# A change to a kernel

A Trainium2 kernel in Tile for eight cores. Each change is traced through the code before it is run; then its result is given, and at the end why.

## The inputs

From the reference program:

~~~python
kernel_name = 'mk_seq_preln_d1_jaxref_r8_d4a0fb'
~~~

The reference program's inputs, by name, type and shape, before any split over the cores:

~~~text
L0_attn_x: bfloat16 [2, 1024, 128]
L0_attn_Wq: bfloat16 [512, 128]
L0_attn_Wk: bfloat16 [512, 128]
L0_attn_Wv: bfloat16 [1024, 128]
L0_attn_Wg: bfloat16 [1024, 128]
L0_attn_Wo: bfloat16 [128, 1024]
L0_attn_gn_weight: bfloat16 [1024]
L0_attn_gn_bias: bfloat16 [1024]
L0_ffn_centroids: bfloat16 [8, 128]
L0_ffn_ln_g: bfloat16 [8, 128]
L0_ffn_ln_b: bfloat16 [8, 128]
L0_ffn_W1: bfloat16 [8, 128, 512]
L0_ffn_b1: bfloat16 [8, 512]
L0_ffn_W2: bfloat16 [8, 512, 128]
L0_ffn_b2: bfloat16 [8, 128]
~~~

## The kernel

This version passes the check below. Lines that stand in the diff are not repeated here, as marked.

~~~python
import numpy as np
import ml_dtypes
import concourse.bass as bass
import concourse.tile as tile
from concourse import mybir
from concourse.kernels.custom_comms.operand import get_peer_info
from concourse.libnrt import PhysicalAddress, ArmIdentity
BF = mybir.dt.bfloat16
F32 = mybir.dt.float32
ALU = mybir.AluOpType
ACT = mybir.ActivationFunctionType
AX = mybir.AxisListType
GROUPS = [list(range(8))]
EPS = 1e-5
NH, HD, VD, TL = 8, 64, 128, 256
def input_shard_spec():
    return {"L0_attn_x": ("core_a", ("core_b", "hbm"), None)}
def _consts():
    bf = ml_dtypes.bfloat16
    ident = np.eye(128, dtype=np.float32)
    cen = ident - 1.0 / 128
# ... lines 22 to 27 stand in the diff
    for r in range(8):
        for c in range(2):
            t = 256 * (r % 4) + c * 128 + s
            ang = t[:, None] * inv[None, :]
            for qk in range(2):
                g = gam[None, :] ** (t[:, None] * (1.0 if qk else -1.0))
                if qk:
                    g = g * HD**-0.5
# ... lines 36 to 48 stand in the diff
    sb = es.enter_context(tc.tile_pool(name="sb", bufs=1))
    wk = es.enter_context(tc.tile_pool(name="wk", bufs=3))
    pt = es.enter_context(tc.tile_pool(name="pt", bufs=3, space=bass.MemoryType.PSUM))
    po = es.enter_context(tc.tile_pool(name="po", bufs=4, space=bass.MemoryType.PSUM))
    pp = es.enter_context(tc.tile_pool(name="pp", bufs=1, space=bass.MemoryType.PSUM))
    def psum(shape, dt=F32, name="b"):
# ... lines 55 to 61 stand in the diff
    cb = sb.tile([128, 384], BF, name="cb_s")
    Y.dma_start(out=cb[:], in_=cb_d[:, :])
    ident, cen, mask = cb[:, 0:128], cb[:, 128:256], cb[:, 256:384]
    def wload(key, n, eng):
        w = sb.tile([128, n, 128], BF, name="w_" + key)
        eng.dma_start(out=w[:], in_=ins["L0_attn_" + key].rearrange("(p n) h -> p n h", n=n))
        return w
# ... lines 69 to 102 stand in the diff
    V.memset(rcv[:], 0.0)
    eps = sb.tile([128, 1], F32, name="eps")
    V.memset(eps[:], EPS)
    ones = sb.tile([128, 1], BF, name="ones")
    G.memset(ones[:], 1.0)
    mhalf = sb.tile([128, 2], F32, name="mhalf")
    G.memset(mhalf[:], -0.5)
    iota8 = sb.tile([8, 1], F32, name="iota8")
    G.iota(iota8[:], pattern=[[0, 1]], base=0, channel_multiplier=1, allow_small_or_imprecise_dtypes=True)
    P = pp.tile([128, 512], F32, name="P")
# ... lines 113 to 133 stand in the diff
    def ev_w(p, n, name, eng):
        t = sb.tile([128, n * 128], BF, name=name)
        pv = p[:].rearrange("h (n p) -> h p n", n=n)
# ... lines 137 to 144 stand in the diff
    wvT = sb.tile([128, 1024], BF, name="wvT")
    def tr_v(j):
        p = psum([128, 512])
        for i in range(4):
            T.matmul(p[:, i * 128 : i * 128 + 128], wv_n[:, j * 4 + i, :], cen, start=True, stop=True)
# ... lines 150 to 171 stand in the diff
        b = wk.tile([128, 8, 2, 32], BF, name="rb")
# ... lines 173 to 197 stand in the diff
    def state(dst, c, first):
        for pr in range(4):
            for hp in range(2):
                h = pr * 2 + hp
                T.matmul(
                    dst[64 * hp : 64 * hp + 64, pr, :],
                    kr[c][:, h * 64 : h * 64 + 64],
                    v[c][:, h * 128 : h * 128 + 128],
                    start=(first and pr == 0), stop=True, skip_group_check=True,
                )
# ... lines 208 to 263 stand in the diff
    sg = sb.tile([128, 4, 2, 256], BF, name="sg")
    def gate(j):
        p = psum([128, 2, 256])
# ... lines 267 to 286 stand in the diff
            for hp in range(2):
                T.matmul(
                    sp[c, hp][:, pr, :],
                    kT[64 * hp : 64 * hp + 64, pr, c * 128 : c * 128 + 128],
# ... lines 291 to 297 stand in the diff
        sm[c, hp] = m
    def mask_s(c, hp):
        m0 = sb.tile([128, 4, 128], BF, name=f"sr{c}{hp}")
        S.copy(m0[:], sp[c, hp][:])
# ... lines 302 to 344 stand in the diff
                for j in (j0, j1):
                    h = BANKS[j][i]
                    lo = 64 * (h % 2)
                    if part == 0:
                        T.matmul(
                            oT[j][:, i, :], sinv[lo : lo + 64, h // 2, :], qT[lo : lo + 64, h // 2, :],
                            start=(i == 0), stop=False, skip_group_check=True,
                        )
                    else:
                        T.matmul(
                            oT[j][:, i, 128:256], s0[lo : lo + 64, h // 2, :], qT[lo : lo + 64, h // 2, 128:256],
                            start=False, stop=False, skip_group_check=True,
                        )
    def local(j):
        for i, h in enumerate(BANKS[j]):
            for c in range(2):
                T.matmul(
                    oT[j][:, i, c * 128 : c * 128 + 128],
                    v[c][:, h * 128 : h * 128 + 128],
                    sm[c, h % 2][:, h // 2, :],
                    start=False, stop=True, skip_group_check=True,
                )
    def evac(j):
# ... lines 368 to 373 stand in the diff
                T.matmul(
# ... lines 375 to 494 stand in the diff
        hT = wk.tile([128, 4, 256], BF, name="hT")
        ps2 = []
        for f2 in range(2):
            p = psumo([128, 2, 256])
            ps2.append(p)
# ... lines 500 to 579 stand in the diff
    if not _BY_LOGICAL:
        for k in range(128):
            a = ArmIdentity(k, n=128)
            _BY_LOGICAL[a.logical] = a.pa
    return _BY_LOGICAL[logical]
~~~

## The check

Each version is built for the chip and then run in the instruction-level simulator with its race detector on. The run must end, and the outputs must be finite and agree with the reference within bounds. A version can fail by a data race, a semaphore race, a deadlock, NaN or inf, wrong values, a read of memory that it has not written, or a refusal by the build. The simulator fills memory that was never written with NaN and refuses most reads of bytes that still belong to an earlier tile. Tile gives a tile its slot at its first write; tiles of one tag take their slots in the order in which the code first writes them, while other ready work may be reordered; a deadlock over slots is found when the kernel is built.

## Change 1, to the kernel above

~~~diff
--- before.py
+++ after.py
@@ -22,6 +22,11 @@
     s = np.arange(128)
     mask = (s[None, :] >= s[:, None]).astype(np.float32)
     cb = np.concatenate([ident, cen, mask], axis=1).astype(bf)
+    perm = np.zeros((128, 2, 2, 128), np.float32)
+    for c in range(2):
+        for t in range(128):
+            perm[t, c, t % 2, 64 * c + t // 2] = 1.0
+    perm = perm.reshape(128, 512).astype(bf)
     gam = 1.0 - np.exp2(-5.0 - np.arange(NH))
     inv = 1.0 / 10000.0 ** (np.arange(0, HD, 2) / HD)
     tab = np.zeros((8, 128, 2, 2, 2, NH, 32), np.float64)
@@ -36,13 +41,14 @@
                 tab[r, :, qk, c, 0] = g[:, :, None] * np.cos(ang)[:, None, :]
                 tab[r, :, qk, c, 1] = g[:, :, None] * np.sin(ang)[:, None, :]
     tab = tab.reshape(8, 128, 2, 1024).astype(np.float32).astype(bf)
-    return cb, tab
+    return cb, tab, perm
 def kernel(tc, ins, outs):
     nc = tc.nc
     V, S, G, T, Y = nc.vector, nc.scalar, nc.gpsimd, nc.tensor, nc.sync
-    cb_np, tab_np = _consts()
+    cb_np, tab_np, perm_np = _consts()
     cb_d = nc.inline_tensor(cb_np, name="cb")
     tab_d = nc.inline_tensor(tab_np, name="tab")
+    perm_d = nc.inline_tensor(perm_np, name="perm")
     out = outs[0]
     from contextlib import ExitStack
     es = ExitStack()
@@ -55,7 +61,7 @@
         return pt.tile(shape, dt, name=name, tag="b")
     def psumo(shape, dt=F32, name="o"):
         return po.tile(shape, dt, name=name, tag="o")
-    order = es.enter_context(tc.manual_schedule())
+    es.enter_context(tc.manual_schedule())
     S.preload_act_table(ACT.Silu)
     x = sb.tile([128, 2, 128], BF, name="x")
     Y.dma_start(out=x[:], in_=ins["L0_attn_x"][0].rearrange("(c p) h -> p c h", p=128))
@@ -69,34 +75,34 @@
     wk_n = wload("Wk", 4, Y)
     wv_n = sb.tile([128, 8, 128], BF, name="w_Wv")
     wv_v = ins["L0_attn_Wv"].rearrange("(n p) h -> p n h", p=128)
-    S.dma_start(out=wv_n[:, 0:4], in_=wv_v[:, 0:4])
+    Y.dma_start(out=wv_n[:, 0:4], in_=wv_v[:, 0:4])
     tab = sb.tile([128, 2, 2, 2, 8, 32], BF, name="tab_s")
     tabf = tab[:].rearrange("p q c s h f -> p q (c s h f)")
-    pid = Y.partition_id()
-    Y.dma_start(out=tabf[:, 0], in_=tab_d[bass.ds(pid, 1), :, 0, :].rearrange("r p f -> (r p) f"))
-    S.dma_start(out=wv_n[:, 4:8], in_=wv_v[:, 4:8])
+    pid = S.partition_id()
+    S.dma_start(out=tabf[:, 0], in_=tab_d[bass.ds(pid, 1), :, 0, :].rearrange("r p f -> (r p) f"))
+    Y.dma_start(out=wv_n[:, 4:8], in_=wv_v[:, 4:8])
+    wo_n = sb.tile([128, 1024], BF, name="wo_n")
+    Y.dma_start(out=wo_n[:], in_=ins["L0_attn_Wo"][:, :])
     wq_n = wload("Wq", 4, Y)
-    Y.dma_start(out=tabf[:, 1], in_=tab_d[bass.ds(pid, 1), :, 1, :].rearrange("r p f -> (r p) f"))
-    wg_n = wload("Wg", 8, Y)
-    small = sb.tile([8, 5, 128], BF, name="small")
+    S.dma_start(out=tabf[:, 1], in_=tab_d[bass.ds(pid, 1), :, 1, :].rearrange("r p f -> (r p) f"))
+    gw_b = sb.tile([128, 1024], BF, name="gw_b")
+    gb_b = sb.tile([128, 1024], BF, name="gb_b")
+    def bload(t, key):
+        Y.dma_start(out=t[:], in_=ins[key].rearrange("(o c) -> o c", o=1).broadcast_to([128, 1024]))
+    bload(gw_b, "L0_attn_gn_weight")
+    small = sb.tile([8, 3, 128], BF, name="small")
     b1n = sb.tile([8, 512], BF, name="b1n")
     b2n = sb.tile([8, 128], BF, name="b2n")
-    wo_n = sb.tile([128, 1024], BF, name="wo_n")
-    Y.dma_start(out=small[:, 0], in_=ins["L0_attn_gn_weight"].rearrange("(h v) -> h v", h=8))
-    Y.dma_start(out=small[:, 1], in_=ins["L0_attn_gn_bias"].rearrange("(h v) -> h v", h=8))
-    Y.dma_start(out=small[:, 4], in_=ins["L0_ffn_centroids"][:, :])
-    Y.dma_start(out=wo_n[:], in_=ins["L0_attn_Wo"][:, :])
-    Y.dma_start(out=small[:, 2], in_=ins["L0_ffn_ln_g"][:, :])
-    Y.dma_start(out=small[:, 3], in_=ins["L0_ffn_ln_b"][:, :])
+    Y.dma_start(out=small[:, 0], in_=ins["L0_ffn_centroids"][:, :])
+    wg_n = wload("Wg", 8, Y)
+    Y.dma_start(out=small[:, 1], in_=ins["L0_ffn_ln_g"][:, :])
+    Y.dma_start(out=small[:, 2], in_=ins["L0_ffn_ln_b"][:, :])
     Y.dma_start(out=b1n[:], in_=ins["L0_ffn_b1"][:, :])
     Y.dma_start(out=b2n[:], in_=ins["L0_ffn_b2"][:, :])
+    bload(gb_b, "L0_attn_gn_bias")
     w1 = sb.tile([128, 8, 512], BF, name="w1")
     w2 = sb.tile([128, 8, 4, 128], BF, name="w2")
-    for g in range(2):
-        Y.dma_start(out=w1[:, g * 4 : g * 4 + 4], in_=ins["L0_ffn_W1"][g * 4 : g * 4 + 4].rearrange("e d f -> d e f"))
-        Y.dma_start(
-            out=w2[:, g * 4 : g * 4 + 4], in_=ins["L0_ffn_W2"][g * 4 : g * 4 + 4].rearrange("e (p j) d -> p e j d", j=4)
-        )
+    perm = sb.tile([128, 2, 2, 128], BF, name="perm_s")
     warm = sb.tile([128, 512], BF, name="warm")
     V.memset(warm[:], 0.0)
     rcv = sb.tile([128, 3, 512], BF, name="rcv")
@@ -113,21 +119,28 @@
     def spin(n, cols=512):
         for _ in range(n):
             T.matmul(P[:, 0:cols], warm[:, 0:128], warm[:, 0:cols], start=True, stop=True)
-    spin(6)
+    spin(7)
+    cx = ExitStack()
+    cc = cx.enter_context(
+        tc.collective(replica_groups=GROUPS, sems=1, shared_outs=[rcv[:]], alternate_barrier_sems=True)
+    )
     st = sb.tile([128, 2, 6], F32, name="st")
     mv = sb.tile([128, 2, 2], F32, name="mv")
     rs = sb.tile([128, 2], F32, name="rs")
+    xc = sb.tile([128, 2, 128], BF, name="xc")
     xh = sb.tile([128, 2, 128], BF, name="xh")
     for c in range(2):
         V.bn_stats(st[:, c, :], x[:, c, :])
     for c in range(2):
         V.bn_aggr(mv[:, c, :], st[:, c, :])
+    for c in range(2):
+        V.tensor_scalar(xc[:, c, :], x[:, c, :], mv[:, c, 0:1], None, ALU.subtract)
     V.tensor_scalar(rs[:], mv[:, :, 1], EPS, None, ALU.add)
     G.tensor_tensor(rs[:], rs[:], mhalf[:], ALU.pow)
-    for c in range(2):
-        V.tensor_scalar(xh[:, c, :], x[:, c, :], mv[:, c, 0:1], rs[:, c : c + 1], ALU.subtract, ALU.mult)
-    def tr_w(w, n):
-        p = psum([128, n * 128], BF)
+    gat = sb.tile([128, 8, 256], BF, name="gat")
+    G.memset(gat[:], 0.0)
+    def tr_w(w, n, pool):
+        p = pool([128, n * 128], BF)
         for i in range(n):
             T.transpose(p[:, i * 128 : i * 128 + 128], w[:, i, :], ident)
         return p
@@ -137,8 +150,11 @@
         tv = t[:].rearrange("h (p n) -> h p n", n=n)
         (S.copy if eng is S else V.tensor_copy)(tv, pv)
         return t
-    wk_p = tr_w(wk_n, 4)
+    wk_p = tr_w(wk_n, 4, psum)
     wkT = ev_w(wk_p, 4, "wkT", S)
+    xc_p = psumo([128, 256], BF, name="xc_p")
+    for c in range(2):
+        T.transpose(xc_p[:, c * 128 : c * 128 + 128], xc[:, c, :], ident)
     xr_p = psum([128, 256], BF)
     for c in range(2):
         T.transpose(xr_p[:, c * 128 : c * 128 + 128], x[:, c, :], ident)
@@ -150,22 +166,19 @@
         return p
     wv0_p = tr_v(0)
     S.copy(wvT[:, 0:512], wv0_p[:])
-    xT_p = psumo([128, 256], BF, name="xT_p")
-    for c in range(2):
-        T.transpose(xT_p[:, c * 128 : c * 128 + 128], xh[:, c, :], ident)
+    xcT = sb.tile([128, 256], BF, name="xcT")
+    V.tensor_copy(xcT[:], xc_p[:])
     xrT = sb.tile([128, 256], BF, name="xrT")
     V.tensor_copy(xrT[:], xr_p[:])
-    xT = sb.tile([128, 256], BF, name="xT")
-    V.tensor_copy(xT[:], xT_p[:])
-    wv1_p = tr_v(1)
-    V.tensor_copy(wvT[:, 512:1024], wv1_p[:])
+    for c in range(2):
+        V.tensor_scalar(xh[:, c, :], xc[:, c, :], rs[:, c : c + 1], None, ALU.mult)
     def proj(wT, c, pool):
         p = pool([128, 512])
-        T.matmul(p[:], xT[:, c * 128 : c * 128 + 128], wT, start=True, stop=True)
+        T.matmul(p[:], xcT[:, c * 128 : c * 128 + 128], wT, start=True, stop=True)
         return p
-    def raw_of(p, eng=S):
+    def raw_of(p, c):
         raw = wk.tile([128, 8, 2, 32], BF, name="raw")
-        S.copy(raw[:].rearrange("p h t f -> p (h t f)"), p[:])
+        S.activation(raw[:].rearrange("p h t f -> p (h t f)"), p[:], ACT.Copy, scale=rs[:, c : c + 1])
         return raw
     def rot_mul(raw, idx, c):
         a = wk.tile([128, 8, 2, 32], BF, name="ra")
@@ -173,25 +186,35 @@
         V.tensor_mul(a[:], raw[:], tab[:, idx, c, 0].unsqueeze(2).broadcast_to([128, 8, 2, 32]))
         V.tensor_mul(b[:], raw[:], tab[:, idx, c, 1].unsqueeze(2).broadcast_to([128, 8, 2, 32]))
         return a, b
-    def rot_add(ab, nm, engs):
+    def rot_add(ab, nm):
         a, b = ab
         o = sb.tile([128, 8, 2, 32], BF, name=nm)
-        engs[0].tensor_sub(o[:, :, 0, :], a[:, :, 0, :], b[:, :, 1, :])
-        engs[1].tensor_add(o[:, :, 1, :], a[:, :, 1, :], b[:, :, 0, :])
+        V.tensor_sub(o[:, :, 0, :], a[:, :, 0, :], b[:, :, 1, :])
+        V.tensor_add(o[:, :, 1, :], a[:, :, 1, :], b[:, :, 0, :])
         return o[:].rearrange("p h t f -> p (h t f)")
     k_p = [proj(wkT[:], c, psumo) for c in range(2)]
-    kraw = [raw_of(k_p[0]), raw_of(k_p[1])]
+    kraw = [raw_of(k_p[c], c) for c in range(2)]
     v = [sb.tile([128, 1024], BF, name=f"v{c}") for c in range(2)]
-    for c in range(2):
-        for j in range(2):
-            p = proj(wvT[:, j * 512 : j * 512 + 512], c, psum)
-            S.copy(v[c][:, j * 512 : j * 512 + 512], p[:])
-    wq_p = tr_w(wq_n, 4)
+    def vproj(c, j):
+        p = proj(wvT[:, j * 512 : j * 512 + 512], c, psum)
+        S.activation(v[c][:, j * 512 : j * 512 + 512], p[:], ACT.Copy, scale=rs[:, c : c + 1])
+    xh_p = psumo([128, 256], BF, name="xh_p")
+    for c in range(2):
+        T.transpose(xh_p[:, c * 128 : c * 128 + 128], xh[:, c, :], ident)
+    xT = sb.tile([128, 256], BF, name="xT")
+    V.tensor_copy(xT[:], xh_p[:])
+    vproj(0, 0)
+    wv1_p = tr_v(1)
+    vproj(1, 0)
     kr = []
     ab = rot_mul(kraw[0], 0, 0)
-    kr.append(rot_add(ab, "kr0", (V, G)))
+    V.tensor_copy(wvT[:, 512:1024], wv1_p[:])
+    kr.append(rot_add(ab, "kr0"))
     ab = rot_mul(kraw[1], 0, 1)
-    kr.append(rot_add(ab, "kr1", (V, G)))
+    kr.append(rot_add(ab, "kr1"))
+    vproj(0, 1)
+    vproj(1, 1)
+    wq_p = tr_w(wq_n, 4, psumo)
     wqT = ev_w(wq_p, 4, "wqT", V)
     A0 = psumo([128, 4, 128], name="A0")
     A = psumo([128, 4, 128], name="A")
@@ -208,56 +231,75 @@
     def tp(src, c, p):
         for i in range(4):
             T.transpose(p[:, i, c * 128 : c * 128 + 128], src[c][:, i * 128 : i * 128 + 128], ident)
+    kT_p = psum([128, 4, 256], BF)
+    tp(kr, 0, kT_p)
+    tp(kr, 1, kT_p)
     state(A0, 0, True)
     state(A, 0, True)
-    kT_p = psum([128, 4, 256], BF)
-    tp(kr, 0, kT_p)
     state(A, 1, False)
-    tp(kr, 1, kT_p)
     snd = sb.tile([128, 512], BF, name="snd")
     S.copy(snd[:], A[:].rearrange("p a b -> p (a b)"))
+    S.copy(w1[:, 0, 0:1], snd[:, 0:1])
+    kT = sb.tile([128, 4, 256], BF, name="kT")
+    V.tensor_copy(kT[:], kT_p[:])
+    for g in range(2):
+        Y.dma_start(out=w1[:, g * 4 : g * 4 + 4], in_=ins["L0_ffn_W1"][g * 4 : g * 4 + 4].rearrange("e d f -> d e f"))
+    for g in range(2):
+        Y.dma_start(
+            out=w2[:, g * 4 : g * 4 + 4], in_=ins["L0_ffn_W2"][g * 4 : g * 4 + 4].rearrange("e (p j) d -> p e j d", j=4)
+        )
+    Y.dma_start(out=perm[:].rearrange("p c a q -> p (c a q)"), in_=perm_d[:, :])
+    woWn = sb.tile([128, 1024], BF, name="woWn")
+    woBn = sb.tile([128, 1024], BF, name="woBn")
+    RI = sb.tile([128, 136], BF, name="RI")
+    idf = sb.tile([128, 128], F32, name="idf")
+    G.tensor_mul(woWn[:], wo_n[:], gw_b[:])
+    (sem,) = cc.sems
+    for arm in tc.SwitchCoreId([mybir.EngineType.Pool], n=128):
+        me = arm.logical % 8
+        base = arm.logical - me
+        r = me % 4
+        for d in range(3):
+            if r + d + 1 < 4:
+                info = get_peer_info(arm.pa, _pa_of(arm, base + me + d + 1))
+                cc.remote_dma(
+                    rcv[:, d, :], snd[:], remote_sem=sem, pid=info.peer_pid,
+                    routing_id=info.peer_routing_id, dma_engine_mask=info.peer_dma_mask,
+                )
+        if r == 3:
+            cc.wait_entry_barrier(synchronizes=[rcv[:]])
+        n = sum(bin(get_peer_info(_pa_of(arm, base + me - d - 1), arm.pa).peer_dma_mask).count("1") for d in range(r))
+        if n:
+            cc.wait_inc(sem, n, acquire=[rcv[:]])
+    cx.close()
+    cc = cx.enter_context(
+        tc.collective(replica_groups=GROUPS, sems=1, shared_outs=[gat[:]], alternate_barrier_sems=True)
+    )
+    q_p = [proj(wqT[:], c, psumo) for c in range(2)]
+    qraw = [raw_of(q_p[c], c) for c in range(2)]
     s0 = sb.tile([128, 4, 128], BF, name="s0")
     S.copy(s0[:], A0[:])
-    kT = sb.tile([128, 4, 256], BF, name="kT")
-    V.tensor_copy(kT[:], kT_p[:])
-    with tc.collective(replica_groups=GROUPS, sems=1, shared_outs=[rcv[:]], alternate_barrier_sems=True) as cc:
-        (sem,) = cc.sems
-        for arm in tc.SwitchCoreId([mybir.EngineType.Pool], n=128):
-            me = arm.logical % 8
-            base = arm.logical - me
-            r = me % 4
-            for d in range(3):
-                if r + d + 1 < 4:
-                    info = get_peer_info(arm.pa, _pa_of(arm, base + me + d + 1))
-                    cc.remote_dma(
-                        rcv[:, d, :], snd[:], remote_sem=sem, pid=info.peer_pid,
-                        routing_id=info.peer_routing_id, dma_engine_mask=info.peer_dma_mask,
-                    )
-            if r == 3:
-                cc.wait_entry_barrier(synchronizes=[rcv[:]])
-            n = sum(bin(get_peer_info(_pa_of(arm, base + me - d - 1), arm.pa).peer_dma_mask).count("1") for d in range(r))
-            if n:
-                cc.wait_inc(sem, n, acquire=[rcv[:]])
-    gat = sb.tile([128, 8, 256], BF, name="gat")
-    G.memset(gat[:], 0.0)
-    q_p = [proj(wqT[:], c, psumo) for c in range(2)]
-    qraw = [raw_of(q_p[0]), raw_of(q_p[1])]
-    wg_p = tr_w(wg_n, 8)
+    wg_p = tr_w(wg_n, 8, psum)
     wgT = ev_w(wg_p, 8, "wgT", S)
-    vT_p = psum([128, 72], BF)
-    for i in range(5):
+    vT_p = psum([128, 56], BF)
+    for i in range(3):
         T.transpose(vT_p[:, i * 8 : i * 8 + 8], small[:, i, :], ident[0:8, 0:8])
     b1v = b1n[:].rearrange("e (p j) -> e j p", j=4)
-    b1Tv = vT_p[:, 40:72].rearrange("p (j e) -> p j e", j=4)
+    b1Tv = vT_p[:, 24:56].rearrange("p (j e) -> p j e", j=4)
     for j in range(4):
         T.transpose(b1Tv[:, j, :], b1v[:, j, :], ident[0:8, 0:8])
     qr = []
     ab = rot_mul(qraw[0], 1, 0)
-    qr.append(rot_add(ab, "qr0", (V, V)))
+    qr.append(rot_add(ab, "qr0"))
     ab = rot_mul(qraw[1], 1, 1)
-    qr.append(rot_add(ab, "qr1", (V, V)))
-    qT_p = psumo([128, 4, 256], BF, name="qT_p")
-    tp(qr, 0, qT_p)
+    qr.append(rot_add(ab, "qr1"))
+    vT = sb.tile([128, 24], BF, name="vT")
+    V.tensor_copy(vT[:], vT_p[:, 0:24])
+    cent, lnb = vT[:, 0:8], vT[:, 16:24]
+    lng = sb.tile([128, 8], F32, name="lng")
+    V.tensor_copy(lng[:], vT_p[:, 8:16])
+    b1T = sb.tile([128, 32], F32, name="b1T")
+    V.tensor_copy(b1T[:].rearrange("p (e j) -> p e j", j=4), vT_p[:, 24:56].rearrange("p (j e) -> p e j", j=4))
     BANKS = [(0, 2), (1, 3), (4, 6), (5, 7)]
     JO = [0, 2, 1, 3]
     bank_of = {h: (j, i) for j, hs in enumerate(BANKS) for i, h in enumerate(hs)}
@@ -267,20 +309,16 @@
         for i, h in enumerate(BANKS[j]):
             T.matmul(p[:, i, :], wgT[:, h * 128 : h * 128 + 128], xT[:], start=True, stop=True)
         S.activation(sg[:, j], p[:], ACT.Silu)
+    qT_p = psumo([128, 4, 256], BF, name="qT_p")
+    tp(qr, 0, qT_p)
     gate(0)
+    gate(2)
     tp(qr, 1, qT_p)
     qT = sb.tile([128, 4, 256], BF, name="qT")
     V.tensor_copy(qT[:], qT_p[:])
-    vT = sb.tile([128, 40], BF, name="vT")
-    V.tensor_copy(vT[:], vT_p[:, 0:40])
-    gnw, gnb, lnb, cent = vT[:, 0:8], vT[:, 8:16], vT[:, 24:32], vT[:, 32:40]
-    lng = sb.tile([128, 8], F32, name="lng")
-    V.tensor_copy(lng[:], vT_p[:, 16:24])
-    b1T = sb.tile([128, 32], F32, name="b1T")
-    V.tensor_copy(b1T[:].rearrange("p (e j) -> p e j", j=4), vT_p[:, 40:72].rearrange("p (j e) -> p e j", j=4))
     sm = {}
     sp = {}
-    for c in range(2):
+    def scores(c):
         for hp in range(2):
             sp[c, hp] = psumo([128, 4, 128], name="sc")
         for pr in range(4):
@@ -291,7 +329,6 @@
                     qT[64 * hp : 64 * hp + 64, pr, c * 128 : c * 128 + 128],
                     start=True, stop=True,
                 )
-    gate(2)
     def mask_v(c, hp):
         m = sb.tile([128, 4, 128], BF, name=f"sm{c}{hp}")
         V.tensor_mul(m[:], sp[c, hp][:], mask.unsqueeze(1).broadcast_to([128, 4, 128]))
@@ -302,43 +339,44 @@
         m = sb.tile([128, 4, 128], BF, name=f"sm{c}{hp}")
         G.affine_select(m[:], m0[:], pattern=[[0, 4], [1, 128]], compare_op=ALU.is_ge, fill=0.0, base=0, channel_multiplier=-1)
         sm[c, hp] = m
+    G.tensor_copy(RI[:, 0:128], ident)
+    G.tensor_copy(idf[:], ident)
+    scores(0)
+    scores(1)
     mask_v(0, 0)
-    mask_s(1, 0)
+    mask_v(1, 0)
     mask_v(0, 1)
-    mask_v(1, 1)
+    mask_s(1, 1)
     gate(1)
     gate(3)
-    S.preload_act_table(ACT.Sqrt)
+    G.tensor_mul(woBn[:], wo_n[:], gb_b[:])
     sin = sb.tile([128, 512], BF, name="sin")
     V.tensor_add(sin[:], rcv[:, 0, :], rcv[:, 1, :])
     V.tensor_add(sin[:], sin[:], rcv[:, 2, :])
     sinv = sin[:].rearrange("p (a b) -> p a b", a=4)
     cc_p = psum([128, 8])
     T.matmul(cc_p[:], cen, cent, start=True, stop=True)
-    RI = sb.tile([128, 136], BF, name="RI")
     clo = sb.tile([128, 8], BF, name="clo")
-    idf = sb.tile([128, 128], F32, name="idf")
-    G.tensor_copy(RI[:, 0:128], ident)
-    G.tensor_copy(idf[:], ident)
     V.tensor_copy(RI[:, 128:136], cc_p[:])
     V.tensor_sub(clo[:], cc_p[:], RI[:, 128:136])
-    woT_p = psum([128, 8, 128], BF)
-    for h in range(8):
-        T.transpose(woT_p[:, h, :], wo_n[:, h * 128 : h * 128 + 128], ident)
-    wc_p = psum([128, 8, 8])
-    for h in range(8):
-        T.matmul(wc_p[:, h, :], wo_n[:, h * 128 : h * 128 + 128], RI[:, 128:136], start=True, stop=False)
-        T.matmul(wc_p[:, h, :], wo_n[:, h * 128 : h * 128 + 128], clo[:], start=False, stop=True)
-    woW = sb.tile([128, 8, 136], BF, name="woW")
-    woB = sb.tile([128, 8, 136], BF, name="woB")
-    V.tensor_mul(woW[:, :, 0:128], woT_p[:], gnw.unsqueeze(2).broadcast_to([128, 8, 128]))
-    V.tensor_mul(woW[:, :, 128:136], wc_p[:], gnw.unsqueeze(2).broadcast_to([128, 8, 8]))
+    def wo_tr(wn, name, eng):
+        t = sb.tile([128, 8, 136], BF, name=name)
+        p = psum([128, 8, 128], BF)
+        for h in range(8):
+            T.transpose(p[:, h, :], wn[:, h * 128 : h * 128 + 128], ident)
+        pc = psum([128, 8, 8])
+        for h in range(8):
+            T.matmul(pc[:, h, :], wn[:, h * 128 : h * 128 + 128], RI[:, 128:136], start=True, stop=False)
+            T.matmul(pc[:, h, :], wn[:, h * 128 : h * 128 + 128], clo[:], start=False, stop=True)
+        f = S.copy if eng is S else V.tensor_copy
+        f(t[:, :, 0:128], p[:])
+        f(t[:, :, 128:136], pc[:])
+        return t
     oT = {}
     for j in JO:
         oT[j] = psumo([128, 2, 256], name="oT")
     yw = sb.tile([128, 4, 512], BF, name="yw")
     sq = sb.tile([128, 4, 512], BF, name="sq")
-    ss_p = psum([128, 2, 8])
     def cross(j0, j1):
         for i in range(2):
             for part in range(2):
@@ -368,6 +406,31 @@
         of = oT[j][:].rearrange("p a b -> p (a b)")
         S.activation(sq[:, j], of, ACT.Square)
         V.tensor_mul(yw[:, j], of, sg[:, j].rearrange("p a b -> p (a b)"))
+    woW = wo_tr(woWn, "woW", S)
+    S.preload_act_table(ACT.Sqrt)
+    cross(0, 1)
+    cross(2, 3)
+    for j in JO:
+        local(j)
+    evac(0)
+    evac(2)
+    woB = wo_tr(woBn, "woB", V)
+    evac(1)
+    evac(3)
+    Pv = P[:, 0:272].rearrange("p (c n) -> p c n", c=2)
+    for c in range(2):
+        xs = xrT[:, c * 128 : c * 128 + 128]
+        T.matmul(Pv[:, c, :], xs, RI[:], start=(c == 0), stop=False, skip_group_check=True)
+        T.matmul(Pv[:, c, 128:136], xs, clo[:], start=False, stop=False, skip_group_check=True)
+    def gate_bias():
+        for c in range(2):
+            for h in range(8):
+                j, i = bank_of[h]
+                T.matmul(
+                    Pv[:, c, :], sg[:, j, i, c * 128 : c * 128 + 128], woB[:, h, :],
+                    start=False, stop=False, skip_group_check=True,
+                )
+    ss_p = psum([128, 2, 8])
     def sums(j):
         for i in range(2):
             for c in range(2):
@@ -375,120 +438,115 @@
                     ss_p[:, c, j * 2 + i : j * 2 + i + 1], sq[:, j, i * 256 + c * 128 : i * 256 + c * 128 + 128], ones[:],
                     start=True, stop=True,
                 )
-    cross(0, 1)
-    cross(2, 3)
-    for j in JO:
-        local(j)
-    for j in JO[0:2]:
-        evac(j)
-    V.tensor_mul(woB[:, :, 0:128], woT_p[:], gnb.unsqueeze(2).broadcast_to([128, 8, 128]))
-    V.tensor_mul(woB[:, :, 128:136], wc_p[:], gnb.unsqueeze(2).broadcast_to([128, 8, 8]))
-    for j in JO[2:4]:
-        evac(j)
-    Pv = P[:, 0:272].rearrange("p (c n) -> p c n", c=2)
-    for c in range(2):
-        xs = xrT[:, c * 128 : c * 128 + 128]
-        T.matmul(Pv[:, c, :], xs, RI[:], start=(c == 0), stop=False, skip_group_check=True)
-        T.matmul(Pv[:, c, 128:136], xs, clo[:], start=False, stop=False, skip_group_check=True)
-        for h in range(8):
-            j, i = bank_of[h]
-            T.matmul(
-                Pv[:, c, :], sg[:, j, i, c * 128 : c * 128 + 128], woB[:, h, :],
-                start=False, stop=False, skip_group_check=True,
-            )
-    for j in JO:
-        sums(j)
-    rg = sb.tile([128, 2, 8], F32, name="rg")
-    S.activation(rg[:], ss_p[:], ACT.Sqrt, bias=eps[:], scale=1.0 / 128)
-    V.reciprocal(rg[:], rg[:])
     w1g = sb.tile([128, 8, 512], BF, name="w1g")
-    for e in range(8):
+    for e in range(5):
         G.tensor_scalar(w1g[:, e], w1[:, e], lng[:, e : e + 1], None, ALU.mult)
     w1v = w1[:].rearrange("d e (p j) -> d e j p", j=4)
     w1gv = w1g[:].rearrange("d e (p j) -> d e j p", j=4)
     HJ = [(j, i) for j in JO for i in range(2)]
     groups = [(g0, range(g0, min(g0 + 3, 8)), c) for g0 in (0, 3, 6) for c in range(2)]
     ph = {}
-    for g0, ks, c in groups:
-        p = psumo([128, 3, 136], name="ph") if g0 < 6 else psum([128, 3, 136])
-        for k in ks:
-            j, i = HJ[k]
-            T.matmul(
-                p[:, k - g0, :], yw[:, j, i * 256 + c * 128 : i * 256 + c * 128 + 128], woW[:, BANKS[j][i], :],
-                start=True, stop=True,
-            )
-        ph[g0, c] = p
+    def heads(g0):
+        for g, ks, c in groups:
+            if g == g0:
+                p = psumo([128, 3, 136], name="ph") if g0 < 6 else psum([128, 3, 136])
+                for k in ks:
+                    j, i = HJ[k]
+                    T.matmul(
+                        p[:, k - g0, :], yw[:, j, i * 256 + c * 128 : i * 256 + c * 128 + 128], woW[:, BANKS[j][i], :],
+                        start=True, stop=True,
+                    )
+                ph[g0, c] = p
+    heads(0)
+    for j in JO:
+        sums(j)
+    rg = sb.tile([128, 2, 8], F32, name="rg")
+    S.activation(rg[:], ss_p[:], ACT.Sqrt, bias=eps[:], scale=1.0 / 128)
+    V.reciprocal(rg[:], rg[:])
+    heads(3)
+    heads(6)
+    gate_bias()
     us = {}
     rgk = [j * 2 + i for j, i in HJ]
+    rgo = rg[:].rearrange("p c (a b i) -> p c b a i", a=2, b=2)
+    rgs = sb.tile([128, 2, 8], F32, name="rgs")
+    V.tensor_copy(rgs[:].rearrange("p c (b a i) -> p c b a i", a=2, b=2), rgo)
     for g0, ks, c in groups:
         u = sb.tile([128, 3, 136], BF, name=f"u{c}{g0}")
-        for k in ks:
-            sc_ = rg[:, c, rgk[k] : rgk[k] + 1]
-            if c == 0 or g0 == 6:
-                V.tensor_scalar(u[:, k - g0], ph[g0, c][:, k - g0], sc_, None, ALU.mult)
-            else:
-                S.activation(u[:, k - g0], ph[g0, c][:, k - g0], ACT.Copy, scale=sc_)
+        n = len(ks)
+        if c == 0 or g0 == 6:
+            V.tensor_mul(u[:, 0:n], ph[g0, c][:, 0:n], rgs[:, c, g0 : g0 + n].unsqueeze(2).broadcast_to([128, n, 136]))
+        else:
+            for k in ks:
+                S.activation(u[:, k - g0], ph[g0, c][:, k - g0], ACT.Copy, scale=rg[:, c, rgk[k] : rgk[k] + 1])
         us[g0, c] = u
-    for c in range(2):
-        for g0 in (0, 3, 6):
+    for g0 in (0, 3, 6):
+        for c in range(2):
             for k in range(g0, min(g0 + 3, 8)):
                 T.matmul(Pv[:, c, :], ident, us[g0, c][:, k - g0, :], start=False, stop=(k == 7), skip_group_check=True)
-    st2 = sb.tile([128, 2, 6], F32, name="st2")
-    mv2 = sb.tile([128, 2, 2], F32, name="mv2")
-    va = sb.tile([128, 2, 2], F32, name="va")
-    xn = sb.tile([128, 2, 128], BF, name="xn")
-    mx = sb.tile([128, 2, 8], F32, name="mx")
-    ix = sb.tile([128, 2, 8], mybir.dt.uint32, name="ix")
-    ixb = sb.tile([128, 2], BF, name="ixb")
-    for c in range(2):
-        V.bn_stats(st2[:, c, :], Pv[:, c, 0:128])
-    for c in range(2):
-        V.bn_aggr(mv2[:, c, :], st2[:, c, :])
-    V.tensor_scalar(va[:, 1, :], mv2[:, :, 1], 1.0 + EPS, EPS * EPS, ALU.mult, ALU.add)
-    V.tensor_scalar(va[:, 0, :], mv2[:, :, 1], EPS, None, ALU.add)
-    S.activation(va[:], va[:], ACT.Sqrt)
-    for c in range(2):
-        V.max(mx[:, c, :], Pv[:, c, 128:136])
-    for c in range(2):
-        V.max_index(ix[:, c, :], mx[:, c, :], Pv[:, c, 128:136])
-    V.tensor_copy(ixb[:], ix[:, :, 0])
-    V.reciprocal(va[:], va[:])
-    ib_p = psumo([128, 256], BF)
-    for c in range(2):
-        T.transpose(ib_p[:, c * 128 : c * 128 + 128], ixb[:, c : c + 1].broadcast_to([128, 128]), ident)
-    idxB = sb.tile([128, 256], BF, name="idxB")
-    S.copy(idxB[:], ib_p[:])
-    xnT_p = psumo([128, 256], BF)
-    for c in range(2):
-        V.tensor_scalar(xn[:, c, :], Pv[:, c, 0:128], mv2[:, c, 0:1], va[:, 1, c : c + 1], ALU.subtract, ALU.mult)
-        T.transpose(xnT_p[:, c * 128 : c * 128 + 128], xn[:, c, :], ident)
-    xnT = sb.tile([128, 256], BF, name="xnT")
-    V.tensor_copy(xnT[:], xnT_p[:])
-    xm = {}
-    def sel(e, eng):
-        xm[e] = sb.tile([128, 256], BF, name=f"xm{e}")
-        if eng is V:
-            V.scalar_tensor_tensor(xm[e][:], idxB[:], float(e), xnT[:], ALU.is_equal, ALU.mult)
-        else:
-            hit = sb.tile([128, 256], BF, name=f"hit{e}")
-            G.tensor_scalar(hit[:], idxB[:], float(e), None, ALU.is_equal)
-            G.tensor_mul(xm[e][:], hit[:], xnT[:])
-    ohT = sb.tile([8, 256], F32, name="ohT")
-    sel(0, V)
-    sel(1, V)
-    sel(2, V)
-    for e in range(3, 8):
-        sel(e, G)
     b1_p = psum([128, 32])
     for e in range(8):
         for j in range(4):
             T.matmul(b1_p[:, e * 4 + j : e * 4 + j + 1], w1v[:, e, j, :], lnb[:, e : e + 1], start=True, stop=True)
     b1s = sb.tile([128, 32], F32, name="b1s")
+    rb1 = sb.tile([128, 32], BF, name="rb1")
+    st2 = sb.tile([128, 2, 6], F32, name="st2")
+    mv2 = sb.tile([128, 2, 2], F32, name="mv2")
+    va = sb.tile([128, 2, 2], F32, name="va")
+    nb = sb.tile([128, 2], F32, name="nb")
+    xn = sb.tile([128, 2, 128], BF, name="xn")
+    mx = sb.tile([128, 2, 8], F32, name="mx")
+    ix = sb.tile([128, 2, 8], mybir.dt.uint32, name="ix")
+    ixb = sb.tile([128, 2], BF, name="ixb")
+    for c in range(2):
+        V.bn_stats(st2[:, c, :], Pv[:, c, 0:128])
+    for c in range(2):
+        V.bn_aggr(mv2[:, c, :], st2[:, c, :])
+    V.tensor_scalar(va[:, 1, :], mv2[:, :, 1], 1.0 + EPS, EPS * EPS, ALU.mult, ALU.add)
+    V.tensor_scalar(va[:, 0, :], mv2[:, :, 1], EPS, None, ALU.add)
+    S.activation(va[:], va[:], ACT.Sqrt)
+    for c in range(2):
+        V.max(mx[:, c, :], Pv[:, c, 128:136])
+    for c in range(2):
+        V.max_index(ix[:, c, :], mx[:, c, :], Pv[:, c, 128:136])
+    V.reciprocal(va[:], va[:])
+    V.scalar_tensor_tensor(nb[:], mv2[:, :, 0], -1.0, va[:, 1, :], ALU.mult, ALU.mult)
+    V.tensor_copy(ixb[:], ix[:, :, 0])
+    V.tensor_scalar(xn[:, 0, :], Pv[:, 0, 0:128], mv2[:, 0, 0:1], va[:, 1, 0:1], ALU.subtract, ALU.mult)
+    S.activation(xn[:, 1, :], Pv[:, 1, 0:128], ACT.Identity, bias=nb[:, 1:2], scale=va[:, 1, 1:2])
+    ib_p = psumo([128, 256], BF)
+    for c in range(2):
+        T.transpose(ib_p[:, c * 128 : c * 128 + 128], ixb[:, c : c + 1].broadcast_to([128, 128]), ident)
+    xnT_p = psumo([128, 256], BF)
+    for c in range(2):
+        T.transpose(xnT_p[:, c * 128 : c * 128 + 128], xn[:, c, :], ident)
+    idxB = sb.tile([128, 256], BF, name="idxB")
+    V.tensor_copy(idxB[:], ib_p[:])
+    xnT = sb.tile([128, 256], BF, name="xnT")
+    S.copy(xnT[:], xnT_p[:])
+    xm = {}
+    def sel(e, eng, src):
+        xm[e] = sb.tile([128, 256], BF, name=f"xm{e}")
+        if eng is V:
+            V.scalar_tensor_tensor(xm[e][:], idxB[:], float(e), src[:], ALU.is_equal, ALU.mult)
+        else:
+            hit = sb.tile([128, 256], BF, name=f"hit{e}")
+            G.tensor_scalar(hit[:], idxB[:], float(e), None, ALU.is_equal)
+            G.tensor_mul(xm[e][:], hit[:], src[:])
+    ohT = sb.tile([8, 256], F32, name="ohT")
     V.tensor_add(b1s[:], b1_p[:], b1T[:])
-    rb1 = sb.tile([128, 32], BF, name="rb1")
     V.tensor_scalar_max(rb1[:], b1s[:], 0.0)
-    acc = sb.tile([128, 2, 128], F32, name="acc")
-    sc = sb.tile([128, 2, 2], F32, name="scl")
+    sel(0, V, xnT_p)
+    sel(1, V, xnT_p)
+    for e in (5, 6, 7):
+        sel(e, G, xnT)
+    cT_p = psum([128, 8])
+    for e2 in range(8):
+        for j in range(4):
+            T.matmul(
+                cT_p[:, e2 : e2 + 1], w2[:, e2, j, :], rb1[:, e2 * 4 + j : e2 * 4 + j + 1],
+                start=(j == 0), stop=(j == 3),
+            )
     y_p = psum([128, 2, 128], name="y")
     hts = {}
     def up(e):
@@ -500,80 +558,88 @@
             for f in range(2):
                 ft = f2 * 2 + f
                 T.matmul(p[:, f, :], w1gv[:, e, ft, :], xm[e][:], start=True, stop=True)
+        on_v = (1, 3) if e % 4 else (3,)
         for ft in range(4):
             bias = b1s[:, e * 4 + ft : e * 4 + ft + 1]
             p = ps2[ft // 2][:, ft % 2, :]
-            if ft % 2 == 0:
+            if ft in on_v:
+                V.tensor_scalar(hT[:, ft, :], p, bias, 0.0, ALU.add, ALU.max)
+            else:
                 S.activation(hT[:, ft, :], p, ACT.Relu, bias=bias, scale=1.0)
-            else:
-                V.tensor_scalar(hT[:, ft, :], p, bias, 0.0, ALU.add, ALU.max)
         hts[e] = hT
     def down(e):
-        for c in range(2):
+        for a in range(2):
             for ft in range(4):
                 T.matmul(
-                    y_p[:, c, :], hts[e][:, ft, c * 128 : c * 128 + 128], w2[:, e, ft, :],
-                    start=(e == 0 and c == 0 and ft == 0), stop=(e == 7 and ft == 3), skip_group_check=True,
+                    y_p[:, a, :], hts[e][:, ft, a::2], w2[:, e, ft, :],
+                    start=(e == 0 and a == 0 and ft == 0), stop=(e == 7 and ft == 3), skip_group_check=True,
                 )
+    acc = sb.tile([128, 2, 128], F32, name="acc")
+    ahi = sb.tile([128, 2, 128], BF, name="ahi")
+    alo = sb.tile([128, 2, 128], BF, name="alo")
+    sc = sb.tile([128, 2, 2], F32, name="scl")
     up(0)
+    sel(2, V, xnT)
     up(1)
     ct = sb.tile([128, 8], F32, name="ct")
     tot = sb.tile([128, 1], F32, name="tot")
     crow = sb.tile([8, 128], F32, name="crow")
     for e in range(8):
+        if e == 0:
+            V.tensor_reduce(tot[:], cT_p[:], AX.X, ALU.add)
+            V.tensor_scalar(ct[:], cT_p[:], tot[:], None, ALU.subtract)
+            V.tensor_scalar(sc[:, 0, :], va[:, 0, :], 1.0, None, ALU.add)
+            V.tensor_mul(sc[:, 1, :], va[:, 0, :], mv2[:, :, 0])
+        if e in (0, 1):
+            sel(e + 3, V, xnT)
         down(e)
         if e + 2 < 8:
             up(e + 2)
-        if e == 0:
-            cT_p = psum([128, 8])
-            for e2 in range(8):
-                for j in range(4):
-                    T.matmul(
-                        cT_p[:, e2 : e2 + 1], w2[:, e2, j, :], rb1[:, e2 * 4 + j : e2 * 4 + j + 1],
-                        start=(j == 0), stop=(j == 3),
-                    )
-            V.tensor_reduce(tot[:], cT_p[:], AX.X, ALU.add)
-            V.tensor_scalar(ct[:], cT_p[:], tot[:], None, ALU.subtract)
+        if e == 1:
             V.tensor_scalar(ohT[:], idxB[0:8, :], iota8[:], None, ALU.is_equal)
         if e == 2:
             cr_p = psum([8, 128])
             T.transpose(cr_p[:], ct[:], idf[:])
             V.tensor_add(crow[:], cr_p[:], b2n[:])
-            V.tensor_scalar(sc[:, 0, :], va[:, 0, :], 1.0, None, ALU.add)
-            V.tensor_mul(sc[:, 1, :], va[:, 0, :], mv2[:, :, 0])
-        if e in (3, 4):
-            c = e - 3
+        if e in (2, 3):
+            c = e - 2
             V.tensor_scalar(
                 acc[:, c, :], Pv[:, c, 0:128], sc[:, 0, c : c + 1], sc[:, 1, c : c + 1], ALU.mult, ALU.subtract
             )
-        if e == 5:
-            for c in range(2):
-                T.matmul(
-                    y_p[:, c, :], ohT[:, c * 128 : c * 128 + 128], crow[:], start=False, stop=False, skip_group_check=True
-                )
+        if e == 4:
+            G.tensor_copy(ahi[:], acc[:])
+            G.tensor_sub(alo[:], acc[:], ahi[:])
+            for a in range(2):
+                T.matmul(y_p[:, a, :], ohT[:, a::2], crow[:], start=False, stop=False, skip_group_check=True)
+        if e == 6:
+            for a in range(2):
+                for c in range(2):
+                    for t in (ahi, alo):
+                        T.matmul(
+                            y_p[:, a, :], perm[:, c, a, :], t[:, c, :], start=False, stop=False, skip_group_check=True
+                        )
     mine = sb.tile([128, 2, 128], BF, name="mine")
-    for c in range(2):
-        V.tensor_add(mine[:, c, :], y_p[:, c, :], acc[:, c, :])
-    with tc.collective(replica_groups=GROUPS, sems=1, shared_outs=[gat[:]], alternate_barrier_sems=True) as cc:
-        (sem,) = cc.sems
-        for arm in tc.SwitchCoreId([mybir.EngineType.Pool], n=128):
-            me = arm.logical % 8
-            base = arm.logical - me
-            info = get_peer_info(arm.pa, _pa_of(arm, base))
-            if me:
-                cc.remote_dma(
-                    gat[:, me, :], mine[:], remote_sem=sem, pid=info.peer_pid,
-                    routing_id=info.peer_routing_id, dma_engine_mask=info.peer_dma_mask,
-                )
-            else:
-                G.tensor_copy(gat[:, 0, :], mine[:].rearrange("p a b -> p (a b)"))
-                cc.wait_entry_barrier(synchronizes=[gat[:]])
-                n = sum(bin(get_peer_info(_pa_of(arm, base + k), arm.pa).peer_dma_mask).count("1") for k in range(1, 8))
-                cc.wait_inc(sem, n, acquire=[gat[:]])
-    ov = out[:, :, :].flatten().rearrange("(r c p h) -> p r c h", r=8, c=2, p=128)
-    gv = gat[:].rearrange("p r (c h) -> p r c h", c=2)
-    Y.dma_start(out=ov[:, 0:4], in_=gv[:, 0:4])
-    S.dma_start(out=ov[:, 4:8], in_=gv[:, 4:8])
+    V.tensor_copy(mine[:, 0, :], y_p[:, 0, :])
+    S.copy(mine[:, 1, :], y_p[:, 1, :])
+    (sem,) = cc.sems
+    for arm in tc.SwitchCoreId([mybir.EngineType.Pool], n=128):
+        me = arm.logical % 8
+        base = arm.logical - me
+        info = get_peer_info(arm.pa, _pa_of(arm, base))
+        if me:
+            cc.remote_dma(
+                gat[:, me, :], mine[:], remote_sem=sem, pid=info.peer_pid,
+                routing_id=info.peer_routing_id, dma_engine_mask=info.peer_dma_mask,
+            )
+        else:
+            G.tensor_copy(gat[:, 0, :], mine[:].rearrange("p a b -> p (a b)"))
+            cc.wait_entry_barrier(synchronizes=[gat[:]])
+            n = sum(bin(get_peer_info(_pa_of(arm, base + k), arm.pa).peer_dma_mask).count("1") for k in range(1, 8))
+            cc.wait_inc(sem, n, acquire=[gat[:]])
+    cx.close()
+    ov = out[:, :, :].flatten().rearrange("(r q f) -> q r f", r=8, q=128)
+    Y.dma_start(out=ov[:, 0:4], in_=gat[:, 0:4])
+    S.dma_start(out=ov[:, 4:8], in_=gat[:, 4:8])
     es.close()
 _BY_LOGICAL = {}
 def _pa_of(arm, logical):
~~~

### Trace

1. The diff, in order:
   - `_consts` adds `perm` [128, 512] bf16; `perm_d` holds it. The name `order` goes.
   - Load queues are reshuffled. `gw_b`, `gb_b` (broadcast loads) and `perm_s` are new, and `small` shrinks to three rows.
   - The collective contexts move into `cx`, opened early and closed after each switch. The `gat` memset moves up.
   - LayerNorm splits into `xc`, then `xh`. K, V and Q project from `xcT` and scale by `rs` at evacuation.
   - PSUM tags "b" (3 slots) and "o" (4 slots) get a new order: `xc_p`, `xh_p`, `vproj`, `scores`, `wo_tr`, `heads`.
   - `woWn`/`woBn` are prescaled on GpSimd; `wo_tr` transposes them.
   - The `w1g` loop goes from `range(8)` to `range(5)`.
   - `rgs`, `nb`, `sel(e, eng, src)`, an earlier `cT_p`, and split engines in `up`.
   - `down` writes even/odd tokens (`a::2`); the residual enters through `perm`; the output layout changes.

2. Constants and names. Does a removed name still have a reader? `order` is read nowhere in the printed code. `perm[t, c, t % 2, 64 * c + t // 2]` places token 128c+t at row q=64c+t//2, parity t%2, so the token is 2q+a. For c=1, t=5 this is q=66, a=1, token 133, which is right. `hts[e][:, ft, a::2]` and `ohT[:, a::2]` pick the same 128 tokens. The output `(r q f)` with f = 256 puts parity 0 before parity 1, which matches.

3. `small` indices: row 0 centroids, row 1 `ln_g`, row 2 `ln_b`. Transposed columns are 0:8, 8:16 and 16:24. `cent = vT[:, 0:8]`, `lnb = vT[:, 16:24]`, `lng` from 8:16, and `b1T` from 24:56. All three agree with the loads.

4. LayerNorm algebra. `xc` is x minus the mean; `proj` yields token rows on partitions, so `scale=rs[:, c : c + 1]` is the right per-partition factor. The Trainium skill gives ScalarE `func(scale * in + bias)` with scale as a [128,1] operand, so the operand is legal. `xT` still comes from `xh` and serves the gates. This closes.

5. Tag "b", three slots, in code order: `wk_p` (read by `ev_w`), `xr_p`, `wv0_p`, then `vproj(0,0)` after `wk_p` is done, `wv1_p` after the `xrT` copy, and `vproj(1,0)` after `wv0_p`. The `wvT` copy precedes `vproj(0,1)`. Next come `kT_p` (read before `wg_p`), `vT_p` (read before `gate(0)`), the gates, `cc_p`, two `wo_tr` pairs, `ss_p`, and two `ph` tiles at g0=6. Then `b1_p` takes the `ss_p` slot freed by `rg`. `cT_p`, `y_p` and `cr_p` end it; only `y_p` lives long. No writer waits on a later reader.

6. Tag "o", four slots: `xc_p`, `k_p` twice, `xh_p`, `wq_p` in the `xc_p` slot, `A0` and `A` in the `k_p` slots, and two `q_p` in the `xh_p` and `wq_p` slots. `s0` frees `A0` after `qraw`. Could `scores(0)` and `scores(1)` together overfill? They need four slots; `qT_p` has been copied before them and `q_p` is read, so four are free. Then come `oT` four, `ph` four after all `evac` calls, `ib_p`/`xnT_p`, and `up` two at a time. `sel(0, V, xnT_p)` and `sel(1, V, xnT_p)` precede `up(0)`. No cycle.

7. `S.copy(w1[:, 0, 0:1], snd[:, 0:1])` writes a column that the following `w1` load overwrites; a write-after-write that Tile orders. It only delays the load.

8. `rgs` order. `rg` index is 2j+i with j=2a+b; the destination is (b a i), so j runs 0,2,1,3. That equals `JO`, hence `HJ`. `rgs[:, c, g0 : g0 + n]` matches heads k=g0.. and closes.

9. New operands by engine. `G.tensor_mul(woWn[:], wo_n[:], gw_b[:])` is SBUF only. VectorE `sel` reads `idxB` from SBUF and `xnT_p` from PSUM, one PSUM tensor, which the Trainium skill's PSUM page permits; the GpSimd calls get `xnT` in SBUF.

10. `w1g = sb.tile([128, 8, 512], BF, name="w1g")` is followed by `for e in range(5): G.tensor_scalar(w1g[:, e], w1[:, e], lng[:, e : e + 1], None, ALU.mult)`. The first trip writes expert 0, a middle trip expert 2, the last expert 4. Per partition that is bytes 0 to 5119 of 8192. Who writes experts 5, 6 and 7, bytes 5120 to 8191?

11. Candidates are tested. `w1gv` is only a rearranged view. `for e in (5, 6, 7): sel(e, G, xnT)` writes `xm5` to `xm7` and `hit5` to `hit7`, not `w1g`. Nor does that `sel` multiply by `lng` as a substitute; its source is plain `xnT`. The expert loop writes, among others, `ct`, `crow`, `acc`, `ahi`, `alo`, `sc` and `ohT`, and nowhere `w1g`. The `w1` loads fill `w1`, not `w1g`. The diff and the printed parts together cover every line here, so no hidden writer exists.

12. The reader: `T.matmul(p[:, f, :], w1gv[:, e, ft, :], xm[e][:], start=True, stop=True)` takes every e without a branch. `up(0)` and `up(1)` run before the loop; the trip e=0 calls `up(2)`, e=2 calls `up(4)`, all written. The trip e=3 calls `up(5)`, which reads `w1g[:, 5]`, 1024 bytes per partition that nothing wrote. `up(6)` and `up(7)` do the same. `w1g` is a single-buffer tile with a name of its own, so no earlier tenant gives meaningful contents. The suspicion holds on every core and every schedule.

13. The remaining places, briefly. `cx.close()` ends the first collective before the second is entered, and each `(sem,) = cc.sems` follows its own entry. `gat` is zeroed before its collective is entered, `rcv` likewise. `sel(3)` and `sel(4)` run in trips 0 and 1, ahead of `up(3)` and `up(4)`. `nb` = -mean times `va[:, 1, :]` gives the same xn on ScalarE. `Pv` keeps one `start` at c=0 in bank `P`.

14. Weighing. The slot orders, collectives and layouts close. One fault is certain: the weights of experts 5 to 7 in `w1g` are read by TensorE without having been written. Any NaN downstream is its consequence, so the forecast is a read of unwritten memory, first met at `up(5)`.

Verdict before the run: it reads memory that it has not written, or goes out of bounds (chance of passing: 3 in 100).

### Result

The version read memory that it had not written, or went out of bounds.

~~~text
concourse.bass_interp.WorkerFailure: Worker process crashed during simulation: 1 (exit code 1), 2 (exit code 1), 3 (exit code 1), 4 (exit code 1), 5 (exit code 1), 6 (exit code 1), 7 (exit code 1), 8 (exit code 1)
Worker 1 raised RuntimeError: Attempt to read data for sbuf tensor w1g_867 (id: 82) accessed memory that's uninitialized
(The other workers' errors are in this exception's `raised`, and on stderr.)
~~~

## Trying a fix

Step 12 of the trace found this fault. The message's `w1g_867` is the tile `w1g`, and its uninitialized data are experts 5 to 7, left out by `range(5)` and read from `up(5)` on. The message names no expert; all eight workers crashed.

~~~diff
--- before.py
+++ after.py
@@ -440,5 +440,5 @@
                 )
     w1g = sb.tile([128, 8, 512], BF, name="w1g")
-    for e in range(5):
+    for e in range(8):
         G.tensor_scalar(w1g[:, e], w1[:, e], lng[:, e : e + 1], None, ALU.mult)
     w1v = w1[:].rearrange("d e (p j) -> d e j p", j=4)
~~~

The loop now writes all 8192 bytes per partition of `w1g` before any `up` reads it. The inputs `w1` and `lng` are ready for every expert, and the three added GpSimd instructions use no new tile or PSUM slot, so no deadlock should arise. The first fault stopped the run at the expert matmuls, so a later error in `down`, the `perm` residual or the output layout could still show; the trace closes those parts. Chance of passing: 93 in 100.

The patched version passed the check.

The run confirms that writing all eight slices of `w1g` is enough for the check; the patched version was not run on a chip. The patch cures the fault: every expert's weights are scaled by `lng` before `up` reads them. It gives up the shortened loop, so three more GpSimd multiplies stand ahead of `sel` for experts 5 to 7. No other place needs mending. One hunk was tried, and the run tested it alone.

## Why change 1 failed

The deciding rule is the checker's: a matmul's read of bytes in SBUF that nothing has written is refused. It comes from the simulator's tracking of memory, and applies because the matmul in `up` takes each `e` without a branch. Before the change `for e in range(8):` wrote each slice. On a chip the matmuls would multiply leftover SBUF contents into three experts' outputs: harm by the code (not run).

The trace in hindsight. The forecast before the run was right. Steps 10 to 12 decided it and hold: the loop bound, the search for another writer, and the unguarded reader. In step 5, "`b1_p` takes the `ss_p` slot freed by `rg`" was counted again: in code order tag "b" has `ss_p`, two `ph` tiles and then `b1_p`, which fits three slots.

The first result shows that the build completed, so no deadlock over slots was found in steps 5 and 6. The patched version differs only in the loop bound and passed, so the check found no further fault in the rest of the change.

To carry over. When a change shortens a loop that fills slices of a tile, list every slice that the later readers index and find the line that writes each one before its first read.
